# A change to a kernel

A Trainium2 kernel in raw Bass. Each change is traced through the code before it is run; then its result is given, and at the end why.

## The inputs

From the reference program:

~~~python
kernel_name = 'mk_pixart_seq_d4_seqx_r4_d05e4d'
~~~

The reference program's inputs, by name, type and shape:

~~~text
x: float32 [2, 1024, 256]
ctx_1024: float32 [2, 64, 256]
cond_1024: float32 [2, 256]
L0_xcond_Wq: float32 [256, 256]
L0_xcond_bq: float32 [256]
L0_xcond_Wkv: float32 [256, 512]
L0_xcond_bkv: float32 [512]
L0_xcond_Wp: float32 [256, 256]
L0_xcond_bp: float32 [256]
L0_xcond_Wss_q: float32 [256, 512]
L0_xcond_bss_q: float32 [512]
L0_xcond_Wss_kv: float32 [256, 512]
L0_xcond_bss_kv: float32 [512]
L1_xcond_ln_gamma: float32 [256]
L1_xcond_ln_beta: float32 [256]
L1_xcond_Wq: float32 [256, 256]
L1_xcond_Wk: float32 [256, 256]
L1_xcond_Wv: float32 [256, 256]
L1_xcond_router_W: float32 [768, 3]
L1_xcond_router_b: float32 [3]
L1_xcond_e_w1: float32 [3, 768, 512]
L1_xcond_e_b1: float32 [3, 512]
L1_xcond_e_w2: float32 [3, 512, 256]
L1_xcond_e_b2: float32 [3, 256]
L1_xcond_gate_w1: float32 [768, 256]
L1_xcond_gate_b1: float32 [256]
L1_xcond_gate_w2: float32 [256, 256]
L1_xcond_gate_b2: float32 [256]
L1_xcond_out_w: float32 [256, 256]
L1_xcond_out_b: float32 [256]
L2_xcond_W_mod: float32 [256, 1536]
L2_xcond_b_mod: float32 [1536]
L2_xcond_W_qkv: float32 [256, 768]
L2_xcond_b_qkv: float32 [768]
L2_xcond_W_proj: float32 [256, 256]
L2_xcond_b_proj: float32 [256]
L2_xcond_W_qc: float32 [256, 256]
L2_xcond_b_qc: float32 [256]
L2_xcond_W_kvc: float32 [256, 512]
L2_xcond_b_kvc: float32 [512]
L2_xcond_W_cproj: float32 [256, 256]
L2_xcond_b_cproj: float32 [256]
L2_xcond_W_mlp1: float32 [256, 1024]
L2_xcond_b_mlp1: float32 [1024]
L2_xcond_W_mlp2: float32 [1024, 256]
L2_xcond_b_mlp2: float32 [256]
L3_xcond_w_ada: float32 [256, 2304]
L3_xcond_b_ada: float32 [2304]
L3_xcond_w_qkv: float32 [256, 768]
L3_xcond_b_qkv: float32 [768]
L3_xcond_w_so: float32 [256, 256]
L3_xcond_b_so: float32 [256]
L3_xcond_w_q: float32 [256, 256]
L3_xcond_b_q: float32 [256]
L3_xcond_w_kv: float32 [256, 512]
L3_xcond_b_kv: float32 [512]
L3_xcond_w_co: float32 [256, 256]
L3_xcond_b_co: float32 [256]
L3_xcond_w_m1: float32 [256, 2048]
L3_xcond_b_m1: float32 [2048]
L3_xcond_w_m2: float32 [1024, 256]
L3_xcond_b_m2: float32 [256]
~~~

## The kernel

This version passes the check below. Parts that the changes do not touch are left out, as marked.

~~~python
from contextlib import ExitStack
import numpy as np
import concourse.bass as bass
import concourse.mybir as mybir
F32 = mybir.dt.float32
F32R = mybir.dt.float32r
ALU = mybir.AluOpType
ACT = mybir.ActivationFunctionType
X = mybir.AxisListType.X
P = 128
D = 256
KC = D // P
B = 2
L = 1024
T = L // P
NB = 2
TB = T // NB
BLK = TB * P
H = 16
HD = D // H
# ... lines 21 to 27 left out
NC_HID = HID // P
# ... lines 29 to 35 left out
M_SH_A, M_SC_A, M_G_A, M_SH_M, M_SC_M, M_G_M = 8, 10, 12, 14, 16, 18
# ... lines 37 to 40 left out
SCALES = (M_SC_Q, M_SC_KV, M_SC_A, M_SC_M, M3_SC_SA, M3_SC_CA, M3_SC_ML)
# ... lines 42 to 44 left out
C_BQ2, C_BK2, C_BQC, C_BKC, C_BCP, C_BM1 = 76, 78, 80, 82, 84, 86
C_BQ3, C_BK3, C_BQ3C, C_BK3C, C_BM13 = 94, 96, 98, 100, 102
C_COND, C_B2 = 118, 122
N_COL = 128
N_LN, N_Q, N_RES = 8, 3, 8
N_HT = 2 * N_LN + 2
NP = H // 2
N_RING = 2 + H * T + NP
N_KEY = 4 * T * NP + NP
KA = 4 * HD
# ... lines 55 to 61 stand in the diff
N_POOL3 = 5
N_DVE3 = NB * NC_HID - N_POOL3
YT_ORDER = {1: 0, 4: 1, 7: 2}
N_ROW = 8
R_G_A, R_G_SA, R_G_CA, R_BP0, R_B_A, R_BCP, R_B_SA, R_B_CA = range(N_ROW)
def key_entries(p):
    return 2 * max(0, 2 * T * (p + 1) + 2 - LEAD) + p + 1
# ... lines 69 to 73 left out
def build(nc, out, g):
    es = ExitStack()
    with es:
# ... lines 77 to 80 left out
        def keep(name, shape, dt=F32):
# ... lines 82 to 106 left out
        colT = keep("colT", [P, N_COL])
# ... lines 108 to 118 left out
        hT = keep("hT", [P, NB, KC, BLK])
# ... lines 120 to 127 left out
        mxT = keep("mxT", [4 * T, 2, P], F32R)
        filler = keep("filler", [P, BLK], F32R)
        row_of = keep("row_of", [64, B * N_ROW], F32R)
        row_hl = keep("row_hl", [64, D], F32R)
# ... lines 132 to 135 left out
        RA = region(40 * 1024 + 64)
# ... lines 137 to 147 left out
        (wq0, wp0, w1, w2, wv2, wg1, wg2, wout, wqk2), e0 = weights(RA, [
            ("wq0", [P, KC, D]), ("wp0", [P, KC, D]), ("w1", [P, E, KC, RH]),
            ("w2", [P, MC, D]), ("wv2", [P, KC, D]), ("wg1", [P, KC, D]), ("wg2", [P, KC, D]), ("wout", [P, KC, D]),
            ("wqk2", [P, KC, 2 * D])])
        assert e0 <= RC1
        (wproj, wqc, wcp, wm1, wm2, wqkv3, wso, wq3, wco), e1 = weights(RC1, [
            ("wproj", [P, KC, D]), ("wqc", [P, KC, D]), ("wcp", [P, KC, D]), ("wm1", [P, KC, HID]),
            ("wm2", [P, NC_HID, D]), ("wqkv3", [P, KC, 3 * D]), ("wso", [P, KC, D]), ("wq3", [P, KC, D]),
            ("wco", [P, KC, D])])
# ... lines 157 to 208 left out
        qx = at("qx", [P, 4, L], F32R, RA)
        kx = at("kx", [P, 4, L], F32R, RA + 16 * K1)
        dense = [at(n, [P, L], F32R, o) for n, o in (("q_hi", RC2 + 8 * K1), ("q_lo", RA + 32 * K1),
                                                     ("k_hi", RC2), ("k_lo", RC2 + 4 * K1))]
        gates = at("gates", [P, 3, D], F32, RA + 36 * K1)
        v2 = at("v2", [P, T, H * VS + HD], F32, RC2 + 12 * K1)
        pt = at("pt", [P, 8, L], F32, RF + 16 * K1)
        full = [hT[:, qk].rearrange("p c q -> p (c q)") for qk in range(2)]
# ... lines 217 to 234 left out
        ps = es.enter_context(nc.psum_tensor("ps", [P, 8, 512], F32))
        consts_ld, ident_ld, rows_ld, ctx_ld = sem("consts_ld"), sem("ident_ld"), [sem("rows_ld0"), sem("rows_ld1"), sem("rows_ld2")], sem("ctx_ld")
        s_kv_ld, s_q_ld, s_mod_ld, s_kv0_ld, s_an_ld, s_ev_ld = (sem(n) for n in ("s_kv_ld", "s_q_ld", "s_mod_ld", "s_kv0_ld", "s_an_ld", "s_ev_ld"))
        wq_ld, ra_ld, rc1_ld, rc2_ld, out_stored = sem("wq_ld"), sem("ra_ld"), sem("rc1_ld"), sem("rc2_ld"), [sem("out_stored0"), sem("out_stored1")]
# ... lines 239 to 243 left out
        ln_turned, hT_ready = sem("ln_turned"), sem("hT_ready")
# ... lines 245 to 249 left out
        y_done, yT_ready, y_turned, x_final = sem("y_done"), sem("yT_ready"), sem("y_turned"), sem("x_final")
# ... lines 251 to 258 left out
        ot_turned, passed = sem("ot_turned"), sem("passed")
        fill_ld, spread_ld, mrow_ld = sem("fill_ld"), [sem(f"spread_ld{i}") for i in range(4)], [sem("mrow_ld0"), sem("mrow_ld1")]
# ... lines 261 to 266 left out
        v_done, v_ready, v2_clear = sem("v_done"), sem("v_ready"), sem("v2_clear")
        ring_ready, ring_read, hi_ready, lo_ready, full_done, full_ready = (sem(n) for n in (
            "ring_ready", "ring_read", "hi_ready", "lo_ready", "full_done", "full_ready"))
        st_ready, st_read, pv2_done, acc_read, mt_ready = (sem(n) for n in (
# ... lines 271 to 275 left out
        gates_spread, gates_ready, gates_in = sem("gates_spread"), sem("gates_ready"), sem("gates_in")
# ... lines 277 to 302 left out
        def load_constants(eng):
            for tile, name in ((parity, "c_parity"), (head_mask, "c_head_mask"), (ones_ctx, "c_ones_ctx")):
                eng.dma_start(tile[:, :], g[name]).then_inc(consts_ld, 16)
            for i, name in enumerate(("L0_xcond_bkv", "L2_xcond_b_kvc", "L3_xcond_b_kv")):
                eng.dma_start(s_vb[:, i, :], g[name][D:2 * D].unsqueeze(0).broadcast_to([P, D])).then_inc(consts_ld, 16)
            for tile, name, a, z in ((vb2, "L2_xcond_b_qkv", 2 * D, 3 * D), (vb3, "L3_xcond_b_qkv", 2 * D, 3 * D),
                                     (rb, "L1_xcond_router_b", 0, E)):
                eng.dma_start(tile[:, :], g[name][a:z].unsqueeze(0).broadcast_to([P, z - a])).then_inc(consts_ld, 16)
# ... lines 311 to 317 left out
        def _(sp):
# ... lines 319 to 339 left out
            def load_ra():
# ... lines 341 to 344 left out
                sp.dma_start(wqk2[:, :, :], rows(g["L2_xcond_W_qkv"][:, 0:2 * D])).then_inc(ra_ld, 16)
# ... lines 346 to 355 left out
            for b in range(B):
                sp.wait_ge(w2_done, b * 2 * MC + 2 * MC)
                sp.wait_ge(re_done, b * 2 * E + 2 * E)
                for tile, name in ((wproj, "L2_xcond_W_proj"), (wqc, "L2_xcond_W_qc"), (wcp, "L2_xcond_W_cproj"),
# ... lines 360 to 365 stand in the diff
                sp.dma_start(w3b[:, :, :], rows(g["L3_xcond_w_m2"])).then_inc(rc2_ld, 16)
                if b + 1 < B:
                    sp.wait_ge(w32_done, b * NB * NC_HID + NC_HID)
                    load_ra()
# ... lines 370 to 382 left out
        def _(pe):
            def linear(bank, w, m, src, each=None):
                for c in range(KC):
                    if each is not None:
                        pe.wait_ge(each[0], each[1] + c + 1)
                    ins = pe.matmul(ps[:, bank, :], w[:, c, m * P:(m + 1) * P], src[:, c, :],
                                    start=c == 0, stop=c == KC - 1)
                return ins
# ... lines 391 to 492 left out
            for b in range(B):
                v_ctx, kw = v_ctx2[:, b, :, :, :], kw2[:, b, :, :]
                def keep_busy(bank, times):
                    for _ in range(times):
                        pe.matmul(ps[:, bank, :], filler[:, 0:P], filler[:, :], start=True, stop=True)
                def ln(i, k, bank=None, b=b):
                    bank = 4 * k if bank is None else bank
                    for t in range(TB):
                        pe.wait_ge(xhat_ready, b * 2 * N_LN * TB + (2 * i + k) * TB + t + 1)
                        for c in range(KC):
                            ins = pe.transpose(ps[:, bank + c, t * P:(t + 1) * P], xhat[:, TB * k + t, c * P:(c + 1) * P], ident[:, :])
                    ins.then_inc(ln_turned, 1)
# ... lines 505 to 533 left out
                def context_attention(i, norm, col, wq, step, w):
                    t0, h0, u0 = b * T + T // 2 * i, b * 2 * NB + NB * i, b * 2 * N_CU + N_CU * i
# ... lines 536 to 690 left out
                def routed_out(k):
# ... lines 692 to 694 left out
                    for m in range(KC):
                        linear(2 + 4 * k + m, wout, m, rT[k]).then_inc(y_done, 1)
# ... lines 697 to 780 left out
                def values(k):
                    pe.wait_ge(hT_ready, b * 2 * N_HT + 2 * (4 + k + 1))
                    for t in range(TB):
                        for c in range(KC):
                            ins = pe.matmul(ps[:, 4 * k + 2 + t // 2, t % 2 * D:(t % 2 + 1) * D], hT[:, k, c, t * P:(t + 1) * P],
                                            wv2[:, c, :], start=c == 0, stop=c == KC - 1)
# ... lines 787 to 797 stand in the diff
                    n = uses[0]
                    uses[0] += 1
                    if n >= 2:
                        pe.wait_ge(ring_read, b * N_RING + n - 1)
                    return 2 * (n % 2)
                def take_key():
                    n = keys[0]
                    keys[0] += 1
# ... lines 806 to 815 stand in the diff
                    bank = take()
                    for half in range(2):
                        ins = pe.matmul(ps[:, bank + half, :], qx[r, p % 4, t * P:(t + 1) * P], kx[r, p % 4, half * 512:(half + 1) * 512],
                                        start=True, stop=True)
                    ins.then_inc(ring_ready, 1)
                def turn_maxima(p):
                    bank = take_key()
                    pe.wait_ge(mt_ready, b * NP + p + 1)
                    pe.transpose(ps[0:4 * T, bank, 0:P], mhl[:, p % 2, :, :, :].rearrange("p e i t -> p (e i t)").bitcast(F32), ident[:, :]).then_inc(st_ready, 1)
                def key_scores(p, u, half):
                    kc, e = u // 2, u % 2
                    r = slice(64 * e, 64 * e + KA)
                    bank = take_key()
                    entry_of[2 * T * p + u] = keys[0]
                    pe.matmul(ps[:, bank, :], kx[r, p % 4, kc * P:(kc + 1) * P], qx[r, p % 4, half * 512:(half + 1) * 512],
                              start=True, stop=True).then_inc(st_ready, 1)
                def weigh_values(w, part):
                    p, kc = w // T, w % T
                    pe.wait_ge(st_read, b * N_KEY + entry_of[2 * w + 1])
                    if kc == 0 and part == 0 and p >= 1:
                        pe.wait_ge(acc_read, b * NP + p)
                    for e in range(2):
                        for half in range(2):
                            o, q = 32 * (2 * e + half), part * BLK // 2
                            ins = pe.matmul(ps[o:o + 32, 7, q:q + BLK // 2], v2[:, kc, VS * (2 * p + e):VS * (2 * p + e) + 32],
                                            pt[:, (2 * kc + e) % 8, half * BLK + q:half * BLK + q + BLK // 2], start=kc == 0 and part == 0, stop=kc == T - 1 and part == 1)
                    if part == 1:
                        ins.then_inc(pv2_done, 1)
                def finish(p):
                    bank = take()
                    pe.wait_ge(acc_read, b * NP + p + 1)
# ... lines 847 to 867 stand in the diff
                    if m == 2 * T:
                        pe.wait_ge(gates_ready, b + 1)
                    if n >= 0:
                        if n == 0:
                            pe.wait_ge(fill_ld, b * 64 + 64)
# ... lines 873 to 884 stand in the diff
                        weigh_values(i // 2, i % 2)
                    if at_m == 1 and 1 <= q <= NP:
                        turn_maxima(q - 1)
                    if u == 13 and p >= 1:
# ... lines 889 to 892 left out
                finish(NP - 1)
                assert uses == [N_RING] and keys == [N_KEY]
                for k in range(NB):
                    pe.wait_ge(ring_read, b * N_RING + N_RING)
# ... lines 897 to 900 left out
                pe.wait_ge(rc1_ld, b * 9 * 16 + 9 * 16)
                pe.wait_ge(gates_in, b * 3 + 3)
                h0 = b * 2 * N_HT + 12
                projection(R_B_A, 0, wproj, hT, 2, (None, (hT_ready, h0 + 1), (hT_ready, h0 + 2)))
                projection(R_B_A, 1, wproj, hT, 6, (None, (hT_ready, h0 + 3), (hT_ready, h0 + 4)))
# ... lines 906 to 941 left out
                u0 = b * N_UNIT
                def window_linear(k, m):
                    linear(4 * k + m, wqkv3, m, hT[:, k], (hT_ready, b * 2 * N_HT + 2 * (12 + k)) if m == 0 else None).then_inc(qk3_done, 1)
# ... lines 945 to 952 left out
                def window_tokens(u, part):
# ... lines 954 to 956 left out
                    if part == 1:
                        pe.wait_ge(wt_half, u0 + u + 1)
# ... lines 959 to 962 left out
                    if part == 0 and u > TB * KC:
                        pe.wait_ge(wt_read, u0 + u)
                    elif part == 0 and u >= 2:
                        pe.wait_ge(wt_read, u0 + u - 1)
# ... lines 967 to 969 left out
                    ins.then_inc(wt_ready if part else wt_half, 1)
                def window_turn_maxima(k):
                    pe.wait_ge(wt_read, u0 + TB * KC * (k + 1))
# ... lines 973 to 1194 left out
        def _(act):
            def affine(dst, src, scale, bias):
                return act.activation(dst, src, ACT.Identity, bias=bias, scale=scale)
# ... lines 1198 to 1216 left out
            for bb in range(B):
                for c in range(KC):
                    col = C_COND + bb * KC + c
# ... lines 1220 to 1239 left out
            for b in range(B):
                mod = mod2[:, b, :]
                def ln(i, k, cols, bank=None, b=b):
                    bank = 4 * k if bank is None else bank
                    act.wait_ge(ln_turned, b * 2 * N_LN + 2 * i + k + 1)
                    def evict(dst, c):
                        if cols is None:
                            return act.activation(dst, ps[:, bank + c, :], ACT.Copy)
                        table, scale, bias = cols
                        return affine(dst, ps[:, bank + c, :], table[:, scale + c:scale + c + 1], table[:, bias + c:bias + c + 1])
                    def high(c):
                        return hs1[:, k, c, :] if i == 1 else hs[:, k, 0, c, :] if i == 4 else hs3[k][:, c, :]
                    if i in (4, 7):
                        for c in range(KC):
                            evict(high(c), c).then_inc(hs2_hi if i == 4 else hs3_hi, 1)
                    for c in range(KC):
                        evict(hT[:, k, c, :], c).then_inc(hT_ready, 1)
                    if i == 1:
                        for c in range(KC):
                            ins = evict(high(c), c)
                        ins.then_inc(hs1_hi, 1)
# ... lines 1261 to 1270 left out
                def context_attention(i, norm, norm_cols, col, next_ln, cols):
                    h0, u0 = b * 2 * NB + NB * i, b * 2 * N_CU + N_CU * i
                    def maxima(k):
                        act.wait_ge(cm_turned, h0 + k + 1)
                        act.activation(maxT[:, k, :], ps[:, 6 * k, :], ACT.Copy).then_inc(maxT_ready, 1)
                    def exp(u):
                        act.wait_ge(cs_ready, u0 + u + 1)
                        if u >= 2:
                            act.wait_ge(cpv_done, u0 + u - 1)
# ... lines 1280 to 1299 left out
                def evidence_turned(k):
                    act.wait_ge(p1_turned, b * NB + k + 1)
                    act.activation(p1T[:, k, :], ps[:, 2 + 3 * k, :], ACT.Copy).then_inc(p1T_hi, 1)
# ... lines 1303 to 1305 left out
                def gate_hidden(k):
                    act.wait_ge(g1_done, b * NB + k + 1)
                    for m in range(KC):
                        ins = act.activation(g1[k][:, m, :], ps[:, 6 - 4 * k + m, :], ACT.Silu, bias=mod[:, M_HB + MC + m:M_HB + MC + m + 1])
                    ins.then_inc(g1_ready, 1)
                def gate(k):
                    act.wait_ge(g2_done, b * NB + k + 1)
                    for m in range(KC):
                        ins = act.activation(gT[:, k, m, :], ps[:, 2 + m, :], ACT.Sigmoid, bias=colT[:, C_GB2 + m:C_GB2 + m + 1])
# ... lines 1315 to 1320 left out
                for n in range(NB * MC):
# ... lines 1322 to 1325 left out
                    for dst in (rhi[n % 4][:, :], ring[:, n % 4, :]):
                        ins = act.activation(dst, ps[:, n % 2, :], ACT.Silu, bias=mod[:, M_HB + m:M_HB + m + 1])
                    ins.then_inc(h1_act, 1)
                    if n == 1:
                        ln(1, 1, (colT, C_GAMMA, C_BETA))
# ... lines 1331 to 1336 left out
                    elif n == 8:
                        gate_hidden(1)
                    elif n == 11:
                        gate(0)
                    elif n == 13:
# ... lines 1342 to 1357 stand in the diff
                    act.wait_ge(st_ready, b * N_KEY + n + 1)
                    return 4 + n % 3
                def maximum_rows(p):
                    act.activation(mxT[:, p % 2, :], ps[0:4 * T, next_key(), 0:P], ACT.Copy).then_inc(st_read, 1)
                def probabilities(p, u):
                    for half in range(2):
                        n = 2 * T * p + u
                        bank = next_key()
                        if u % 2 == 0 and half == 0 and n >= 8:
                            act.wait_ge(pv2_done, b * T * NP + n // 2 - 3)
                        act.activation(pt[:, u % 8, half * 512:(half + 1) * 512], ps[:, bank, :], ACT.Exp, scale=QK_SCALE).then_inc(st_read, 1)
                def outputs(p):
                    act.wait_ge(pv2_done, b * T * NP + T * p + T)
                    if p >= 2:
# ... lines 1372 to 1391 stand in the diff
                    q, at_m = divmod(m, 2 * T)
                    if m < UNITS:
                        scored += 1
                    if n >= 0:
                        probabilities(p, u)
                    if at_m == 1 and 1 <= q <= NP:
                        maximum_rows(q - 1)
# ... lines 1399 to 1403 left out
                outputs(NP - 1)
                for k in range(NB):
                    for c in range(KC):
                        act.wait_ge(ot_turned, b * NB * KC + k * KC + c + 1)
                        act.activation(hT[:, k, c, :], ps[:, 4 * k + c, :], ACT.Copy).then_inc(hT_ready, 1)
                context_attention(1, 3, None, C_BQC, 4, (mod, M_SC_M, M_SH_M))
# ... lines 1410 to 1413 left out
                for n in range(NB * NC_HID):
# ... lines 1415 to 1418 left out
                    for dst in (gelus[0], gelu):
                        ins = act.activation(dst[:, n % 4, :], ps[:, n % 4, :], ACT.Gelu_apprx_tanh, bias=colT[:, C_BM1 + m:C_BM1 + m + 1])
                    ins.then_inc(h2_ready, 1)
                    if n == 5:
                        ln(4, 1, (mod, M_SC_M, M_SH_M), 6)
                    if n == NC_HID + 1:
                        mlp_out(w22_done, 0, M_G_M, mod[:, M_BG + 2:M_BG + 2 + KC])
# ... lines 1426 to 1439 left out
                u0 = b * N_UNIT
                def window_maxima(k):
                    act.wait_ge(wm_turned, b * NB + k + 1)
                    act.activation(maxW[:, k, :], ps[:, 2 - 2 * k, :], ACT.Copy).then_inc(maxW_ready, 1)
                def window_exp(u):
                    act.wait_ge(ws_ready, u0 + u + 1)
                    if u >= 2:
                        act.wait_ge(wpv_done, u0 + u - 1)
# ... lines 1448 to 1458 left out
                def top_copy(t):
# ... lines 1460 to 1462 left out
                    act.activation(prob3[:, t % 3, :], ps[:, 0:2, :].rearrange("p a n -> p (a n)"), ACT.Copy).then_inc(ts_read, 1)
# ... lines 1464 to 1466 left out
                def turned(t):
                    for half in range(2):
# ... lines 1469 to 1471 left out
                        act.activation(probT[:, t % 2, 4 * half:4 * half + 4, :], ps[:, 2 + half, :].rearrange("p (j q) -> p j q", q=P), ACT.Copy).then_inc(tpT_ready, 1)
                def outputs3(t):
                    act.wait_ge(to_turned, t0 + t + 1)
                    act.activation(oT[:, t // TB, :, t % TB * P:(t % TB + 1) * P], ps[:, 2, 0:D].rearrange("p (c q) -> p c q", c=KC), ACT.Copy).then_inc(toT_ready, 1)
                def hidden(n):
# ... lines 1477 to 1482 left out
                    col = C_BM13 + NC_HID + m
                    affine(up3[k][:, m % 4, :], ps[:, 5, :], 1.0, colT[:, col:col + 1]).then_inc(h3_read, 1)
# ... lines 1485 to 1554 left out
        def _(dve):
# ... lines 1556 to 1687 left out
            for b in range(B):
# ... lines 1689 to 1719 left out
                def context_attention(i, step):
                    t0, u0 = b * T + T // 2 * i, b * 2 * N_CU + N_CU * i
# ... lines 1722 to 1784 left out
                def hidden1_lo(n):
                    dve.wait_ge(h1_act, n0 + n + 1)
                    dve.tensor_tensor(rlo[:, n % 4, :], ring[:, n % 4, :], rhi[n % 4][:, :].bitcast(F32), ALU.subtract).then_inc(h1_ready, 1)
                def add_expert(j):
# ... lines 1789 to 1793 left out
                    for c in range(KC):
                        col = C_B2 + KC * e + c
# ... lines 1796 to 1803 left out
                def gated(k):
                    for m in range(KC):
                        dve.wait_ge(y_done, b * 4 + 2 * k + m + 1)
                        dve.scalar_tensor_tensor(yT[:, k, m, :], ps[:, 2 + 4 * k + m, :], colT[:, C_OUTB + m:C_OUTB + m + 1], gT[:, k, m, :], ALU.add, ALU.mult).then_inc(yT_ready, 1)
# ... lines 1808 to 1816 left out
                def add_v2(k):
                    dve.wait_ge(v_done, b * NB + k + 1)
# ... lines 1819 to 1822 left out
                    ins.then_inc(v_ready, 1)
# ... lines 1824 to 1868 left out
                normalise(b, 2, 1)
                u0 = b * N_RING
                uses = [0]
                def place():
                    n = uses[0]
# ... lines 1874 to 1884 stand in the diff
                def maxima(p):
                    dve.wait_ge(ring_read, u0 + uses[0])
                    link(dve.tensor_copy(mhl[:, p % 2, :, 0, :], mm[:, p % 2, :, :]))
                    dve.tensor_tensor(mhl[:, p % 2, :, 1, :], mm[:, p % 2, :, :], mhl[:, p % 2, :, 0, :].bitcast(F32), ALU.subtract).then_inc(mt_ready, 1)
                def finish(p):
                    acc = place()[:, 0:BLK].rearrange("p (j e h c) -> p j e h c", j=TB, e=2, h=2)
                    link(dve.reciprocal(fr[:, p % 2, :, :].rearrange("p j (e h) -> p j e h", h=2), acc[:, :, :, :, HD]))
                    for half in range(2):
                        ins = dve.tensor_tensor(xhat[:, half * TB:(half + 1) * TB, 2 * HD * p:2 * HD * (p + 1)].rearrange("p t (e d) -> p t e d", d=HD),
                                                acc[:, :, :, half, 0:HD],
# ... lines 1895 to 1901 stand in the diff
                    q, at_m = divmod(m, 2 * T)
                    if m < UNITS:
                        query_maximum(q, at_m)
                        if at_m == 2 * T - 1:
                            maxima(q)
                    if u == 13 and p >= 1:
                        finish(p - 1)
                finish(NP - 1)
                assert uses[0] == N_RING
# ... lines 1911 to 1914 left out
                def tokens_lo(k):
                    dve.wait_ge(hT_ready, b * 2 * N_HT + 2 * (10 + k + 1))
                    dve.tensor_tensor(hs[:, k, 1, :, :], hT[:, k, :, :], hs[:, k, 0, :, :].bitcast(F32), ALU.subtract).then_inc(hs_lo, 1)
                def hidden_lo(n):
                    dve.wait_ge(h2_ready, n0 + n + 1)
                    dve.tensor_tensor(gelus[1][:, n % 4, :], gelu[:, n % 4, :], gelus[0][:, n % 4, :].bitcast(F32), ALU.subtract).then_inc(h2_lo, 1)
# ... lines 1921 to 1955 left out
                def window_divide(u):
# ... lines 1957 to 1960 left out
                    dve.tensor_tensor(oT[:, t // TB, c, t % TB * P:(t % TB + 1) * P], ps[:, 2 + u % 2, 0:P], r, ALU.mult).then_inc(wo_ready, 1)
# ... lines 1962 to 1985 left out
                def best(t):
                    dve.wait_ge(ts_read, t0 + t + 1)
                    dve.sem_inc(passed, 1)
# ... lines 1989 to 2014 left out
                def times(n):
                    k, m = n // NC_HID, n % NC_HID
                    dve.wait_ge(h3_read, n0 + n + 1)
                    dve.tensor_tensor(gate3[k][:, m % 4, :], gate3[k][:, m % 4, :], up3[k][:, m % 4, :], ALU.mult).then_inc(prod_dve, 1)
                def product_lo(n):
                    k, m = n // NC_HID, n % NC_HID
                    dve.wait_ge(h3_hi, n0 + n + 1)
                    dve.tensor_tensor(prod_lo[k][:, m % 4, :], gate3[k][:, m % 4, :], prod_hi[k][:, m % 4, :].bitcast(F32), ALU.subtract).then_inc(lo_dve, 1)
                def add(k, bank):
# ... lines 2024 to 2075 left out
        def _(pool):
# ... lines 2077 to 2085 left out
            for b in range(B):
                def ln(i, blocks=range(NB)):
                    for k in blocks:
                        pool.wait_ge(ve_ready, b * 2 * N_LN + 2 * i + k + 1)
                        pool.tensor_tensor(rstd[:, k, :], ve[:, k, :], minus_half[:, :], ALU.pow).then_inc(rstd_ready, 1)
# ... lines 2091 to 2098 left out
                pool.tensor_tensor(vw[S:2 * S, :], vw2[S:2 * S, b, :], vw[S:2 * S, :].bitcast(F32), ALU.subtract).then_inc(vw_ready, 1)
                pool.wait_ge(vw_ready, b + 1)
                pool.wait_ge(ra_ld, b * N_RA + N_RA)
                pool.sem_inc(passed, 1)
                for i, (parts, w, dims) in enumerate(((w1p, w1, "p e c n -> p (e c n)"), (w2p, w2, "p m n -> p (m n)"))):
                    hi, lo, whole = (t[(slice(None),) * len(t.shape)].rearrange(dims) for t in (parts[0], parts[1], w))
                    pool.tensor_copy(hi, whole).then_inc(weight_hi, 1)
                    pool.wait_ge(weight_hi, b * 7 + i + 1)
# ... lines 2107 to 2163 stand in the diff
                pool.wait_ge(rc1_ld, b * 9 * 16 + 9 * 16)
                pool.sem_inc(passed, 1)
                for i, (parts, w) in enumerate(((w1s, wm1), (w2s, wm2))):
                    pool.tensor_copy(parts[:, 0, :, :], w[:, :, :]).then_inc(weight_hi, 1)
                    pool.wait_ge(weight_hi, b * 7 + 2 + i + 1)
                    pool.tensor_tensor(parts[:, 1, :, :], w[:, :, :], parts[:, 0, :, :].bitcast(F32), ALU.subtract).then_inc(w_split, 1)
                def split3(i, hi, lo, whole):
                    pool.tensor_copy(hi, whole).then_inc(weight_hi, 1)
                    pool.wait_ge(weight_hi, b * 7 + 4 + i + 1)
                    pool.tensor_tensor(lo, whole, hi.bitcast(F32), ALU.subtract).then_inc(w3_split, 1)
                pool.wait_ge(rc2_ld, b * 32 + 32)
                pool.wait_ge(w_split, b * 2 + 2)
                pool.sem_inc(passed, 1)
                split3(0, w3ap[0][:, :, :], w3ap[1][:, :, :], w3a[:, :, :])
                pool.wait_ge(q_done, b * 4 * N_Q + 8)
                pool.sem_inc(passed, 1)
# ... lines 2180 to 2183 left out
                pool.sem_inc(passed, 1)
# ... lines 2185 to 2189 left out
                pool.sem_inc(passed, 1)
# ... lines 2191 to 2193 left out
                def centre(t):
                    pool.wait_ge(top_marked, t0 + t + 1)
                    sc = prob3[:, t % 3, :].rearrange("p (h s) -> p h s", s=S)
                    pool.tensor_tensor(sc, sc, m8[:, t % 2, :, 0].unsqueeze(2).broadcast_to([P, H, S]), ALU.subtract).then_inc(top_sub, 1)
                def tokens3_lo(k):
                    pool.wait_ge(hT_ready, b * 2 * N_HT + 2 * (16 + k + 1))
                    pool.tensor_tensor(hTlo[:, k, :, :], hT[:, k, :, :], hs3[k][:, :, :].bitcast(F32), ALU.subtract).then_inc(hs3_lo[k], 1)
                n0 = b * NB * NC_HID
                def times(n):
                    pool.wait_ge(h3_read, n0 + n + 1)
                    pool.tensor_tensor(gate3[0][:, n % 4, :], gate3[0][:, n % 4, :], up3[0][:, n % 4, :], ALU.mult).then_inc(prod_pool, 1)
                def product_lo(n):
                    pool.wait_ge(h3_hi, n0 + n + 1)
                    pool.tensor_tensor(prod_lo[0][:, n % 4, :], gate3[0][:, n % 4, :], prod_hi[0][:, n % 4, :].bitcast(F32), ALU.subtract).then_inc(lo_pool, 1)
# ... lines 2208 to 2261 left out
~~~

## The check

Each version is built for the chip and then run in the instruction-level simulator with its race detector on. The run must end, and the outputs must be finite and agree with the reference within bounds. A version can fail by a data race, a semaphore race, a deadlock, NaN or inf, wrong values, a read of memory that it has not written, or a refusal by the build. The simulator fills memory that was never written with NaN and refuses most reads of bytes that still belong to an earlier tile.

## Change 1, to the kernel above

~~~diff
--- before.py
+++ after.py
@@ -55,7 +55,7 @@
 N_SPR = 12 * 16
 N_MROW = 4 * 16
 UNITS = H * T
-LEAD = 22
+LEAD = 21
 N_RA = 9 * 16
 N_UNIT = T * KC
 N_CU = NB * KC
@@ -360,6 +360,37 @@
                                    (wm1, "L2_xcond_W_mlp1"), (wm2, "L2_xcond_W_mlp2"), (wqkv3, "L3_xcond_w_qkv"),
                                    (wso, "L3_xcond_w_so"), (wq3, "L3_xcond_w_q"), (wco, "L3_xcond_w_co")):
                     sp.dma_start(tile[:, :, :], rows(g[name])).then_inc(rc1_ld, 16)
+                def spread(p):
+                    if p == NP // 2:
+                        sp.wait_ge(lo_ready, b * 2 + 2)
+                    if p >= 4:
+                        sp.wait_ge(st_ready, b * N_KEY + 4 * T * (p - 3) + p - 2)
+                    for qk, wide in enumerate((qx, kx)):
+                        if p == 0:
+                            sp.wait_ge(ring_read, b * N_RING + qk + 1)
+                        for e in range(2):
+                            r = 32 * (p % 4) + HD * e
+                            for i, part in enumerate(((0, 1, 0), (0, 0, 1))[qk]):
+                                sp.dma_start(wide[64 * e + HD * i:64 * e + HD * (i + 1), p % 4, :], dense[2 * qk + part][r:r + HD, :]).then_inc(spread_ld[p % 4], 16)
+                def maximum_rows(p):
+                    sp.wait_ge(st_read, b * N_KEY + key_entries(p))
+                    for e in range(2):
+                        for i in range(2):
+                            r = 64 * e + 3 * HD + i
+                            o = (2 * e + i) * T
+                            sp.dma_start(qx[r:r + 1, p % 4, :].rearrange("r (t c) -> r t c", c=P), mxT[o:o + T, p % 2, :]).then_inc(mrow_ld[p % 2], 16)
+                sp.wait_ge(y_turned, b * 4 * N_RES + 8)
+                for p in range(3):
+                    spread(p)
+                sp.wait_ge(v_done, b * NB + NB)
+                for i, wide in enumerate((qx, kx)):
+                    for e in range(2):
+                        sp.dma_start(wide[64 * e + 3 * HD:64 * e + KA, :, :], g["c_fill"][i]).then_inc(fill_ld, 16)
+                spread(3)
+                for p in range(NP):
+                    maximum_rows(p)
+                    if p >= 1 and p + 3 < NP:
+                        spread(p + 3)
                 sp.wait_ge(ring_read, b * N_RING + N_RING)
                 sp.wait_ge(pv2_done, b * T * NP + T * NP)
                 sp.dma_start(w3a[:, :, :], rows(g["L3_xcond_w_m1"])).then_inc(rc2_ld, 16)
@@ -787,11 +818,13 @@
                     ins.then_inc(v_done, 1)
                 values(0)
                 routed_out(1)
-                linear(0, wqk2, 0, hT[:, 0])
+                linear(0, wqk2, 0, hT[:, 0]).then_inc(full_done, 1)
                 residual(1, 1)
                 pe.wait_ge(v_ready, b * NB + 1)
-                linear(2, wqk2, KC, hT[:, 0])
+                linear(2, wqk2, KC, hT[:, 0]).then_inc(full_done, 1)
+                keep_busy(6, 9)
                 ln(2, 1)
+                keep_busy(6, 4)
                 uses, keys = [0], [0]
                 entry_of = {}
                 def take():
@@ -806,10 +839,13 @@
                     if n >= 3:
                         pe.wait_ge(st_read, b * N_KEY + n - 2)
                     return 4 + n % 3
-                def queries_keys(c, qk, bank, blocks=range(NB)):
-                    for k in blocks:
-                        ins = linear(bank + k, wqk2, qk * KC + c, hT[:, k])
-                    return ins
+                def full_step(j):
+                    qk, k, c = j // 4, j // 2 % 2, j % 2
+                    if j == 4:
+                        pe.wait_ge(v_ready, b * NB + NB)
+                    ins = pe.matmul(ps[:, 4 + 2 * qk + k, :], wqk2[:, c, (qk * KC + 1) * P:(qk * KC + 2) * P], hT[:, k, c, :], start=c == 0, stop=c == KC - 1)
+                    if j == 7:
+                        ins.then_inc(full_done, 1)
                 def query_scores(p, u):
                     e, t = 1 - u % 2, u // 2
                     r = slice(64 * e, 64 * e + 3 * HD)
@@ -847,21 +883,12 @@
                     for j in range(TB):
                         ins = pe.transpose(ps[:, bank, j * P:(j + 1) * P], accS[:, p % 2, j * P:(j + 1) * P], ident[:, :])
                     ins.then_inc(ring_ready, 1)
-                pe.wait_ge(hT_ready, b * 2 * N_HT + 12)
-                for qk in range(2):
-                    queries_keys(0, qk, take(), (1,)).then_inc(ring_ready, 1)
+                linear(take() + 1, wqk2, 0, hT[:, 1], (hT_ready, b * 2 * N_HT + 10)).then_inc(ring_ready, 1)
+                linear(take() + 1, wqk2, KC, hT[:, 1]).then_inc(ring_ready, 1)
                 values(1)
-                queries_keys(1, 0, 4)
-                pe.wait_ge(v_ready, b * NB + NB)
-                queries_keys(1, 1, 6).then_inc(full_done, 1)
+                full_step(0)
+                full_step(1)
                 pe.wait_ge(v2_clear, b + 1)
-                pe.wait_ge(ring_read, b * N_RING + 2)
-                keep_busy(2, 9)
-                pe.wait_ge(full_ready, b + 1)
-                for j in range(3):
-                    o = N_ROW * b + R_G_A + j
-                    ins = pe.matmul(ps[:, 5 + j // 2, j % 2 * D:(j % 2 + 1) * D], row_of[:, o:o + 1].broadcast_to([64, P]), row_hl[:, :], start=True, stop=True)
-                ins.then_inc(gates_spread, 1)
                 for n in range(-LEAD, UNITS):
                     (p, u), m = divmod(n, 2 * T), n + LEAD
                     q, at_m = divmod(m, 2 * T)
@@ -873,12 +900,22 @@
                         if u == 0:
                             pe.wait_ge(mrow_ld[p % 2], b * N_MROW * NP // 2 + N_MROW * (p // 2 + 1))
                         key_scores(p, u, 0)
-                    if n < 4:
-                        keep_busy(7, 2 if n < 0 else 1)
+                    if m == 7:
+                        pe.wait_ge(full_ready, b * 2 + 1)
+                    if 7 <= m and n < 4:
+                        keep_busy(4 if m < 2 * T else 7, 2 if n < 0 else 1)
                     if m < UNITS:
                         if at_m == 0:
                             pe.wait_ge(spread_ld[q % 4], b * 2 * N_SPR + N_SPR * (q // 4 + 1))
                         query_scores(q, at_m)
+                    if m < 6:
+                        full_step(m + 2)
+                    elif m == 8:
+                        pe.wait_ge(full_ready, b * 2 + 2)
+                        for j in range(3):
+                            o = N_ROW * b + R_G_A + j
+                            ins = pe.matmul(ps[:, 5 + j // 2, j % 2 * D:(j % 2 + 1) * D], row_of[:, o:o + 1].broadcast_to([64, P]), row_hl[:, :], start=True, stop=True)
+                        ins.then_inc(gates_spread, 1)
                     if n >= 0:
                         key_scores(p, u, 1)
                     for i in bursts_of(n):
@@ -1342,16 +1379,15 @@
                         gate(1)
                     elif n == 20:
                         ln(2, 0, (mod, M_SC_A, M_SH_A), 2)
-                ln(2, 1, (mod, M_SC_A, M_SH_A))
                 u0 = b * N_RING
                 keys, turned = [0], {}
-                def high_parts(c, qk):
-                    if c == 0:
-                        act.wait_ge(ring_ready, u0 + qk + 1)
-                        affine(dense[2 * qk][:, :], ps[:, 2 * qk:2 * qk + 2, :].rearrange("p a q -> p (a q)"), 1.0,
-                               colT[:, C_BQ2 + (C_BK2 - C_BQ2) * qk:C_BQ2 + (C_BK2 - C_BQ2) * qk + 1]).then_inc(hi_ready, 1)
-                    else:
-                        act.activation(dense[2 * qk][:, :], full[qk], ACT.Copy).then_inc(hi_ready, 1)
+                def high_part(qk, k):
+                    col = (C_BQ2, C_BK2)[qk]
+                    affine(dense[2 * qk][:, k * BLK:(k + 1) * BLK], ps[:, 2 * qk + k, :], 1.0, colT[:, col:col + 1]).then_inc(hi_ready, 1)
+                for qk in range(2):
+                    act.wait_ge(full_done, b * 3 + qk + 1)
+                    high_part(qk, 0)
+                ln(2, 1, (mod, M_SC_A, M_SH_A))
                 def next_key():
                     n = keys[0]
                     keys[0] += 1
@@ -1372,20 +1408,20 @@
                         act.wait_ge(ring_ready, u0 + turned[p - 2])
                     act.activation(accS[:, p % 2, :], ps[:, 7, :], ACT.Copy).then_inc(acc_read, 1)
                 for qk in range(2):
-                    high_parts(0, qk)
-                act.wait_ge(full_done, b + 1)
+                    act.wait_ge(ring_ready, u0 + qk + 1)
+                    high_part(qk, 1)
+                act.wait_ge(full_done, b * 3 + 3)
                 for qk in range(2):
                     col = (C_BQ2, C_BK2)[qk] + 1
-                    ins = affine(full[qk], ps[:, 4 + 2 * qk:6 + 2 * qk, :].rearrange("p a q -> p (a q)"), 1.0, colT[:, col:col + 1])
-                ins.then_inc(full_ready, 1)
+                    affine(full[qk], ps[:, 4 + 2 * qk:6 + 2 * qk, :].rearrange("p a q -> p (a q)"), 1.0, colT[:, col:col + 1]).then_inc(full_ready, 1)
                 act.wait_ge(gates_spread, b + 1)
                 act.activation(gates[:, 0:2, :], ps[:, 5, :].rearrange("p (j n) -> p j n", j=2), ACT.Copy)
                 act.activation(gates[:, 2, :], ps[:, 6, 0:D], ACT.Copy).then_inc(gates_ready, 1)
-                act.wait_ge(full_ready, b + 1)
+                act.wait_ge(full_ready, b * 2 + 2)
                 for i in range(4):
                     act.wait_ge(spread_ld[i], b * 2 * N_SPR + N_SPR)
                 for qk in range(2):
-                    high_parts(1, qk)
+                    act.activation(dense[2 * qk][:, :], full[qk], ACT.Copy).then_inc(hi_ready, 1)
                 scored = 2
                 for n in range(-LEAD, UNITS):
                     (p, u), m = divmod(n, 2 * T), n + LEAD
@@ -1874,11 +1910,11 @@
                     uses[0] += 1
                     dve.wait_ge(ring_ready, u0 + n + 1)
                     return ps[:, 2 * (n % 2):2 * (n % 2) + 2, :].rearrange("p a q -> p (a q)")
-                def low_parts(qk):
-                    dve.wait_ge(hi_ready, b * 2 * KC + qk + 1)
-                    col = (C_BQ2, C_BK2)[qk]
-                    dve.scalar_tensor_tensor(dense[2 * qk + 1][:, :], place(), colT[:, col:col + 1], dense[2 * qk][:, :].bitcast(F32),
-                                             ALU.add, ALU.subtract).then_inc(ring_read, 1)
+                def low_part(qk, k):
+                    dve.wait_ge(hi_ready, b * 6 + 2 * k + qk + 1)
+                    col, r = (C_BQ2, C_BK2)[qk], slice(k * BLK, (k + 1) * BLK)
+                    return dve.scalar_tensor_tensor(dense[2 * qk + 1][:, r], ps[:, 2 * qk + k, :], colT[:, col:col + 1], dense[2 * qk][:, r].bitcast(F32),
+                                                    ALU.add, ALU.subtract)
                 def query_maximum(p, u):
                     e, t = 1 - u % 2, u // 2
                     return dve.tensor_reduce(mm[:, p % 2, e, t:t + 1], place(), X, ALU.max).then_inc(ring_read, 1)
@@ -1895,7 +1931,10 @@
                                                 fr[:, p % 2, :, :].rearrange("p j (e h) -> p j e h", h=2)[:, :, :, half].unsqueeze(3).broadcast_to([P, TB, 2, HD]), ALU.mult)
                     ins.then_inc(ring_read, 1)
                 for qk in range(2):
-                    low_parts(qk)
+                    low_part(qk, 0)
+                for qk in range(2):
+                    place()
+                    low_part(qk, 1).then_inc(ring_read, 1)
                 add_v2(1)
                 for n in range(-LEAD, UNITS):
                     (p, u), m = divmod(n, 2 * T), n + LEAD
@@ -2107,57 +2146,20 @@
                     pool.tensor_tensor(lo, whole, hi.bitcast(F32), ALU.subtract).then_inc(e_split, 1)
                 ln(1)
                 ln(2)
-                def spread(p):
-                    if p == 0:
-                        pool.wait_ge(ring_read, b * N_RING + 2)
-                    if p == NP // 2:
-                        pool.wait_ge(lo_ready, b * 2 + 2)
-                    if p >= 4:
-                        pool.wait_ge(st_ready, b * N_KEY + 4 * T * (p - 3) + p - 2)
-                    if p == 0 or p >= 4:
-                        pool.sem_inc(passed, 1)
-                    for qk, wide in enumerate((qx, kx)):
-                        for e in range(2):
-                            r = 32 * (p % 4) + HD * e
-                            for i, part in enumerate(((0, 1, 0), (0, 0, 1))[qk]):
-                                pool.dma_start(wide[64 * e + HD * i:64 * e + HD * (i + 1), p % 4, :], dense[2 * qk + part][r:r + HD, :]).then_inc(spread_ld[p % 4], 16)
-                def maximum_rows(p):
-                    pool.wait_ge(st_read, b * N_KEY + key_entries(p))
-                    pool.sem_inc(passed, 1)
-                    for e in range(2):
-                        for i in range(2):
-                            r = 64 * e + 3 * HD + i
-                            o = (2 * e + i) * T
-                            pool.dma_start(qx[r:r + 1, p % 4, :].rearrange("r (t c) -> r t c", c=P), mxT[o:o + T, p % 2, :]).then_inc(mrow_ld[p % 2], 16)
                 pool.wait_ge(h1_done, b * NB * MC + NB * MC)
                 pool.wait_ge(w2_done, b * NB * MC + NB * MC)
                 pool.wait_ge(y_turned, b * 4 * N_RES + 8)
                 pool.sem_inc(passed, 1)
                 pool.memset(v2[:, :, H * VS:], 0.0)
                 pool.memset(v2[:, :, 0:H * VS].rearrange("p t (h d) -> p t h d", d=VS)[:, :, :, HD:VS], 1.0).then_inc(v2_clear, 1)
-                for p in range(3):
-                    spread(p)
-                pool.wait_ge(v_done, b * NB + NB)
+                for qk in range(2):
+                    pool.wait_ge(hi_ready, b * 6 + 4 + qk + 1)
+                    pool.tensor_tensor(dense[2 * qk + 1][:, :], full[qk], dense[2 * qk][:, :].bitcast(F32), ALU.subtract).then_inc(lo_ready, 1)
+                pool.wait_ge(gates_ready, b + 1)
+                pool.wait_ge(rc1_ld, b * 9 * 16 + 9 * 16)
                 pool.sem_inc(passed, 1)
-                for i, wide in enumerate((qx, kx)):
-                    for e in range(2):
-                        pool.dma_start(wide[64 * e + 3 * HD:64 * e + KA, :, :], g["c_fill"][i]).then_inc(fill_ld, 16)
-                spread(3)
-                for p in range(NP):
-                    maximum_rows(p)
-                    if p == 0:
-                        for qk in range(2):
-                            pool.wait_ge(hi_ready, b * 2 * KC + 2 + qk + 1)
-                            pool.tensor_tensor(dense[2 * qk + 1][:, :], full[qk], dense[2 * qk][:, :].bitcast(F32), ALU.subtract).then_inc(lo_ready, 1)
-                    if p >= 1 and p + 3 < NP:
-                        spread(p + 3)
-                    if p in (1, 2, 3):
-                        if p == 1:
-                            pool.wait_ge(gates_ready, b + 1)
-                            pool.wait_ge(rc1_ld, b * 9 * 16 + 9 * 16)
-                            pool.sem_inc(passed, 1)
-                        w = (wproj, wso, wco)[p - 1]
-                        pool.tensor_tensor(w[:, :, :], w[:, :, :], gates[:, p - 1, :].unsqueeze(1).broadcast_to([P, KC, D]), ALU.mult).then_inc(gates_in, 1)
+                for j, w in enumerate((wproj, wso, wco)):
+                    pool.tensor_tensor(w[:, :, :], w[:, :, :], gates[:, j, :].unsqueeze(1).broadcast_to([P, KC, D]), ALU.mult).then_inc(gates_in, 1)
                 ln(3)
                 pool.wait_ge(pv2_done, b * T * NP + T * NP)
                 pool.wait_ge(xhat_ready, b * 2 * N_LN * TB + 8 * TB)
~~~

### Trace

1. The hunks in order.
 - `LEAD` goes from 22 to 21, which shifts `key_entries` and every `range(-LEAD, UNITS)` loop.
 - SP gains `spread`, `maximum_rows` and the `c_fill` loads. These touch `qx`, `kx`, `dense`, `mxT`, and `spread_ld`, `mrow_ld`, `fill_ld`.
 - PE: the two block-0 linears (banks 0 and 2) now increment `full_done`, and `keep_busy(6, …)` is added twice.
 - PE: `queries_keys` becomes `full_step` (banks 4 to 7), interleaved with the scores. The gates matmuls move to m == 8, and the filler goes to bank 4 or 7.
 - ACT: `high_part(qk, k)` works by halves, and `full_ready` now counts 2 per batch.
 - DVE: `low_part` works by halves, with `hi_ready` at 6 per batch.
 - Pool: the DMA helpers go, and the low parts and gate scaling follow one another.

2. Do the new counters agree? `full_done` gets 1 and 2 from the linears and 3 from `full_step(7)`, and ACT waits for `b * 3 + qk + 1` and `b * 3 + 3`. `hi_ready` is raised in the order (0,0), (1,0), (0,1), (1,1), then twice for chunk 1. DVE waits `b * 6 + 2 * k + qk + 1`, giving 1, 2, 3, 4, and Pool waits for 5 and 6. `full_ready` is 1 after banks 4-5 and 2 after banks 6-7. All agree.

3. Ring. `linear(take() + 1, …)` writes bank 1, then bank 3, and raises `ring_ready` to 1 and 2. The `each` waits are 11 and 12, the two chunks of `ln(2, 1)`, since `values(1)` waits for 12. `low_part(0, 1)` raises `ring_read` to 1 after DVE has gone through `low_part(0, 0)`. PE's third `take` (n = 2, bank 0) waits for `ring_read` 1 and the fourth for 2. Banks 0 to 3 are free when rewritten.

4. Full chunk. `full_step(0)` and `(1)` fill bank 4. Trip m = 0 runs j = 2 and m = 5 runs j = 7. Step j == 4 waits for `v_ready` at NB before touching bank 6, which `values(1)` wrote. At m = 7 PE waits for `full_ready` 1 before the filler in bank 4. At m = 8 it waits for 2 before gates go to banks 5 and 6. At m = 16 `gates_ready` precedes the first `take_key` (m = 17, bank 4), and the filler has moved to bank 7. No PSUM overlap appears here.

5. Does `keep_busy(6, 9)` meet a reader of bank 6? `routed_out(1)` wrote banks 6 and 7, and `gated(1)` reads them before `residual(1, 1)` can use `yT`. The banks of `residual` are left out, so a conflict with its reader cannot be decided.

6. Key counts with LEAD 21. `key_entries(0)` = 2·max(0, 18 − 21) + 1 = 1, and `key_entries(1)` = 2·13 + 2 = 28. ACT reaches `maximum_rows(1)` at m = 33, n = 12, after 13 probability units (26 entries) and one earlier maxima entry; its own is the 28th. For `spread(4)` the wait is 32 + 2 = 34: key unit 15 falls at m = 36, after turns at m = 17 and 33. The last maxima, q = 8, is at m = 129, n = 108, inside the loop. The counts hold.

7. Is there a cycle through SP? SP waits `y_turned`, then `ring_read` 1 and 2, and issues slots 0 to 2. It then waits `v_done` and issues the fill and slot 3. ACT waits for all four `spread_ld` before overwriting `dense`, and those DMAs depend on nothing later on ACT. PE reaches m = 8 with only DVE and `spread_ld[0]` behind it, so `gates_spread` fires. `spread(4)` is needed at m = 64 and is available after m = 36. No cycle shows.

8. Reuse of `dense` and `full`. Each `spread` is 2·2·3 = 12 DMAs, 192 counts, which is `N_SPR`. ACT's chunk-1 copy follows 192 on each semaphore, so slots 0 to 3 have read chunk 0. `full[qk]` overwrites `hT` only after `full_done` 3, behind PE's reads. Pool's low part follows `hi_ready` 5 and 6. That is ordered.

9. Do the fill rows and `mxT` rows overlap? Both write rows 48 and 49 of `qx`, and SP does not wait for `fill_ld`. `maximum_rows(0)` follows ACT's wait on `spread_ld[3]`, whose DMAs follow the fill on the same queue. The Trainium skill says a semaphore increment is a strongly ordered write after earlier writes of that engine. The 16-row fill and 16-row spreads each use 16 engines, so this is covered there.

10. Is each moved DMA legal on its new engine? Before, `pool.dma_start(wide[...])` issued them through the software generator. Now `sp.dma_start(wide[64 * e + HD * i:64 * e + HD * (i + 1), p % 4, :], dense[...])` issues them through SP, the hardware generator. The destinations are `qx = at("qx", [P, 4, L], F32R, RA)` and `kx = at("kx", [P, 4, L], F32R, RA + 16 * K1)`, with no `bitcast(F32)` on the operands. `dense` and `mxT` are F32R too.

11. Does the equal dtype on both sides save the spread? The Trainium skill's DMA page says that a cast during a DMA is SWDGE only, that a float32r source is read as float32, and that a float32r destination therefore always casts. It says this restriction is enforced at build time. So a copy from F32R to F32R counts as a cast as well. The first SP spread has an F32R destination and is issued from SP. The `c_fill` loads into `qx`/`kx` and the `mxT` rows into `qx` have the same form.

12. Is there a counterexample among printed SP DMAs? `wproj`, `wqk2` and `w3a` are whole weights. Pool later splits several such weights into rounded and residual parts, and reads `w` without a bitcast while bitcasting the high part. Plain F32 fits that use, though the `weights` helper is left out. No printed SP DMA shows an F32R destination. The line remains open to refusal.

13. Weighing. Counters, ring slots, banks and dependencies close, apart from the hidden residual banks. The DMA move changes the generator while keeping float32r destinations. That is met when the kernel is built, ahead of any possible race at run time, and on every schedule. The forecast is a refusal by the build at the first `sp.dma_start` into `qx`. The remaining doubt is whether an SP DMA between two float32r tensors is accepted after all.

Verdict before the run: the build refuses it (chance of passing: 24 in 100).

### Result

The version was refused by the build.

~~~text
ValueError: only gpsimd can initiate dmas that cast (dtypes that differ, or float32r to float32r), but attempted to cast in_=AP(tensor=SBTensorHandle(name='q_hi_183', shape=VecI64([128, 1024]), dtype=dt.float32r, base_partition=0, manual_sbuf_range=(163456, 167552), manual_base_name='q_hi', donated_from=None), offset=0, ap=[[1024, 16], [1, 1024]], const_val=None, runtime_checks=(), dep_tracking_offset=None) to out=AP(tensor=SBTensorHandle(name='qx_181', shape=VecI64([128, 4, 1024]), dtype=dt.float32r, base_partition=0, manual_sbuf_range=(79424, 95808), manual_base_name='qx', donated_from=None), offset=0, ap=[[4096, 16], [1, 1024]], const_val=None, runtime_checks=(), dep_tracking_offset=None)
  line 2259, in kernel: build(nc, out.ap(), {n: h.ap() for n, h in handles.items()})
  line 317, in build: @block.sync
  line 384, in _: spread(p)
  line 374, in spread: sp.dma_start(wide[64 * e + HD * i:64 * e + HD * (i + 1), p % 4, :], dense[2 * qk + part][r:r + HD, :]).then_inc(spread_ld[p % 4], 16)
~~~

## Trying a fix

Step 11 names it: `q_hi_183` and `qx_181` are both `dt.float32r`, and SP's `spread` copies 16 rows between them. Its `c_fill` and `mxT` copies share the destination type. All three go back to Pool, keeping the rounding destination type that a `bitcast(F32)` would drop; the other rescheduling stays.

~~~diff
--- before.py
+++ after.py
@@ -361,35 +361,4 @@
                                    (wso, "L3_xcond_w_so"), (wq3, "L3_xcond_w_q"), (wco, "L3_xcond_w_co")):
                     sp.dma_start(tile[:, :, :], rows(g[name])).then_inc(rc1_ld, 16)
-                def spread(p):
-                    if p == NP // 2:
-                        sp.wait_ge(lo_ready, b * 2 + 2)
-                    if p >= 4:
-                        sp.wait_ge(st_ready, b * N_KEY + 4 * T * (p - 3) + p - 2)
-                    for qk, wide in enumerate((qx, kx)):
-                        if p == 0:
-                            sp.wait_ge(ring_read, b * N_RING + qk + 1)
-                        for e in range(2):
-                            r = 32 * (p % 4) + HD * e
-                            for i, part in enumerate(((0, 1, 0), (0, 0, 1))[qk]):
-                                sp.dma_start(wide[64 * e + HD * i:64 * e + HD * (i + 1), p % 4, :], dense[2 * qk + part][r:r + HD, :]).then_inc(spread_ld[p % 4], 16)
-                def maximum_rows(p):
-                    sp.wait_ge(st_read, b * N_KEY + key_entries(p))
-                    for e in range(2):
-                        for i in range(2):
-                            r = 64 * e + 3 * HD + i
-                            o = (2 * e + i) * T
-                            sp.dma_start(qx[r:r + 1, p % 4, :].rearrange("r (t c) -> r t c", c=P), mxT[o:o + T, p % 2, :]).then_inc(mrow_ld[p % 2], 16)
-                sp.wait_ge(y_turned, b * 4 * N_RES + 8)
-                for p in range(3):
-                    spread(p)
-                sp.wait_ge(v_done, b * NB + NB)
-                for i, wide in enumerate((qx, kx)):
-                    for e in range(2):
-                        sp.dma_start(wide[64 * e + 3 * HD:64 * e + KA, :, :], g["c_fill"][i]).then_inc(fill_ld, 16)
-                spread(3)
-                for p in range(NP):
-                    maximum_rows(p)
-                    if p >= 1 and p + 3 < NP:
-                        spread(p + 3)
                 sp.wait_ge(ring_read, b * N_RING + N_RING)
                 sp.wait_ge(pv2_done, b * T * NP + T * NP)
@@ -2147,4 +2116,26 @@
                 ln(1)
                 ln(2)
+                def spread(p):
+                    if p == NP // 2:
+                        pool.wait_ge(lo_ready, b * 2 + 2)
+                    if p >= 4:
+                        pool.wait_ge(st_ready, b * N_KEY + 4 * T * (p - 3) + p - 2)
+                        pool.sem_inc(passed, 1)
+                    for qk, wide in enumerate((qx, kx)):
+                        if p == 0:
+                            pool.wait_ge(ring_read, b * N_RING + qk + 1)
+                            pool.sem_inc(passed, 1)
+                        for e in range(2):
+                            r = 32 * (p % 4) + HD * e
+                            for i, part in enumerate(((0, 1, 0), (0, 0, 1))[qk]):
+                                pool.dma_start(wide[64 * e + HD * i:64 * e + HD * (i + 1), p % 4, :], dense[2 * qk + part][r:r + HD, :]).then_inc(spread_ld[p % 4], 16)
+                def maximum_rows(p):
+                    pool.wait_ge(st_read, b * N_KEY + key_entries(p))
+                    pool.sem_inc(passed, 1)
+                    for e in range(2):
+                        for i in range(2):
+                            r = 64 * e + 3 * HD + i
+                            o = (2 * e + i) * T
+                            pool.dma_start(qx[r:r + 1, p % 4, :].rearrange("r (t c) -> r t c", c=P), mxT[o:o + T, p % 2, :]).then_inc(mrow_ld[p % 2], 16)
                 pool.wait_ge(h1_done, b * NB * MC + NB * MC)
                 pool.wait_ge(w2_done, b * NB * MC + NB * MC)
@@ -2153,4 +2144,12 @@
                 pool.memset(v2[:, :, H * VS:], 0.0)
                 pool.memset(v2[:, :, 0:H * VS].rearrange("p t (h d) -> p t h d", d=VS)[:, :, :, HD:VS], 1.0).then_inc(v2_clear, 1)
+                for p in range(3):
+                    spread(p)
+                pool.wait_ge(v_done, b * NB + NB)
+                pool.sem_inc(passed, 1)
+                for i, wide in enumerate((qx, kx)):
+                    for e in range(2):
+                        pool.dma_start(wide[64 * e + 3 * HD:64 * e + KA, :, :], g["c_fill"][i]).then_inc(fill_ld, 16)
+                spread(3)
                 for qk in range(2):
                     pool.wait_ge(hi_ready, b * 6 + 4 + qk + 1)
@@ -2161,4 +2160,8 @@
                 for j, w in enumerate((wproj, wso, wco)):
                     pool.tensor_tensor(w[:, :, :], w[:, :, :], gates[:, j, :].unsqueeze(1).broadcast_to([P, KC, D]), ALU.mult).then_inc(gates_in, 1)
+                for p in range(NP):
+                    maximum_rows(p)
+                    if p >= 1 and p + 3 < NP:
+                        spread(p + 3)
                 ln(3)
                 pool.wait_ge(pv2_done, b * T * NP + T * NP)
~~~

Every DMA with a float32r destination in the changed hunks is again issued by Pool, so this refusal should go. Slots 0 to 3 precede ACT's second high parts, the low parts precede `spread(4)`, and gate scaling needs only trip 8, so Pool makes no cycle. The DMA counts are unchanged. What remains is what the refusal hid: `keep_busy(6, 9)` beside the residual's left-out banks, and the earlier writes of the dense halves. Chance of passing: 66 in 100.

The patched version passed the check.

The pass confirms that the build accepts these copies from Pool; it was not run on a chip. The patch cures the fault for the check but gives up the move to SP, and `maximum_rows(0)` now stands behind the gate scaling. The forecast's "gate scaling needs only trip 8" is false: Pool also waits for `rc1_ld`. The run does not prove any hunk alone, nor that a `bitcast(F32)` would have failed.

## Why change 1 failed

The rule stands in the message: only gpsimd may start a DMA that casts, and a copy from float32r to float32r counts as one. The Trainium skill's DMA page gives the ground: the source is read as float32, so a float32r destination always casts. Before the change the same copies were issued by `pool.dma_start`, which is what protected them. `LEAD` does not bear on it.

On a chip. The build refuses this version, so no program exists and nothing reaches a chip.

The trace in hindsight. The forecast before the run was right. Steps 10 and 11 decided it. The message settles the doubt left open in steps 12 and 13, whether SP might accept the copy.

Step 7 is false in "with only DVE and `spread_ld[0]` behind it": before the gates matmuls at m == 8, PE also waits for `v2_clear` from Pool and for `full_ready` 1 and 2 from ACT. ACT raises `full_ready` before it waits for `gates_spread`, so the step's conclusion stands.

Recounted, `key_entries(0)` = 1, `key_entries(1)` = 28, the `spread(4)` wait of 34 and the 12 DMAs (192 counts) per `spread` hold. Step 5 rests on the left-out banks of `residual`; the patched version keeps both `keep_busy(6, …)` lines and passed with the race detector on.

To carry over. When DMAs move from gpsimd to another engine, check the declared dtype of both operands: dtypes that differ are a cast, a float32r destination counts as a cast even from a float32r source, and only gpsimd may issue either.
